# A change to a kernel

A Trainium2 kernel in raw Bass. Each change is traced through the code before it is run; then its result is given, and at the end why.

## The inputs

From the reference program:

~~~python
kernel_name = 'mk_adj_ffn_d2_adj_r2_33fd1d'
~~~

The reference program's inputs, by name, type and shape:

~~~text
x: float32 [128, 64, 128]
adj: float32 [128, 64, 64]
L0_gnn_weight: float32 [128, 128]
L0_gnn_bias: float32 [128]
L0_ffn_ln1_w: float32 [128]
L0_ffn_ln2_w: float32 [128]
L0_ffn_wq: float32 [128, 128]
L0_ffn_wk: float32 [64, 128]
L0_ffn_wv: float32 [64, 128]
L0_ffn_wo: float32 [128, 128]
L0_ffn_router_w: float32 [8, 128]
L0_ffn_w1: float32 [8, 341, 128]
L0_ffn_w2: float32 [8, 128, 341]
L0_ffn_w3: float32 [8, 341, 128]
L1_gnn_weight: float32 [128, 128]
L1_gnn_bias: float32 [128]
L1_ffn_router_w1: float32 [128, 64]
L1_ffn_router_b1: float32 [64]
L1_ffn_router_w2: float32 [64, 6]
L1_ffn_router_b2: float32 [6]
L1_ffn_expert_w1: float32 [6, 128, 128]
L1_ffn_expert_b1: float32 [6, 128]
L1_ffn_expert_w2: float32 [6, 128, 128]
L1_ffn_expert_b2: float32 [6, 128]
L1_ffn_expert_w3: float32 [6, 128, 128]
L1_ffn_expert_b3: float32 [6, 128]
~~~

## The kernel

This version passes the check below. Parts that the changes do not touch are left out, as marked.

~~~python
from contextlib import ExitStack
import numpy as np
import concourse.bass as bass
from concourse import mybir
P = 128
NB, NN, C = 128, 64, 128
TOK = NB * NN
TG = 4
GT = TG * P
NG = TOK // GT
GR = GT // NN
NH, HD = 4, 32
NE0, HID = 8, 341
# ... lines 14 to 16 left out
R = 2 * P
MB = TOK // R
REG = MB + 1
DUM = NE0 * REG
NBLK = (2 * TOK + NE0 * (R - 1)) // R
NDUM = NE0
ROWS = (DUM + NDUM) * R
# ... lines 24 to 47 left out
class Steps:
    def __init__(self, sem, names):
        self.sem, self.names = sem, names.split()
    def at(self, name, g):
        return g * len(self.names) + (self.names.index(name) + 1)
def signals(sem, names):
    return {n: sem(n) for n in names.split()}
# ... lines 55 to 58 left out
def build(nc, x, adj_t, gnn0_w, gnn0_b, ln1, ln2, wqkv, wo, router0, w13, w2, gnn1_w, gnn1_b,
# ... lines 60 to 63 left out
    V, S, T, G = nc.vector, nc.scalar, nc.tensor, nc.gpsimd
    SCALE = float(HD) ** -0.5
    slots_in = nc.dram_tensor("slots_in", (ROWS, C), f32, kind="Internal").ap()
    deg_dram = nc.dram_tensor("deg_dram", (TOK,), f32, kind="Internal").ap()
    slots_out = nc.dram_tensor("slots_out", (NBLK * R, C), f32, kind="Internal").ap()
    gates_dram = [nc.dram_tensor(f"gates_dram{i}", (NE1, GT), f32, kind="Internal").ap() for i in range(2)]
    def first(g):
        return isinstance(g, int) and g == 0
    def two_tiles(row):
        return slots_in[bass.ds(row, R), :].rearrange("(t p) c -> p t c", p=P)
    with ExitStack() as whole:
# ... lines 75 to 78 left out
        sb, sem = sb_in(whole), sem_in(whole)
        all_banks = whole.enter_context(nc.psum_tensor("banks", [P, 8 * 512], f32))
        banks = [all_banks[:, i * 512:(i + 1) * 512] for i in range(8)]
# ... lines 82 to 84 left out
        base_all, f2_all = sb("base_all", [P, NG * TG, C]), sb("f2_all", [P, NG * TG, C])
# ... lines 86 to 89 left out
        w2_sb = sb("w2_sb", [P, NE0 * KC * C])
        deg_all, deg_t, ld_deg = sb("deg_all", [P, NG * TG]), sb("deg_t", [NG * TG, P]), sem("ld_deg")
        table, due = sb("table", [1, 2, NBLK], i32), sb("due", [1, 8], i32)
        top_all = sb("top_all", [P, NG * TG, 8])
        flat = [sb(f"flat{i}", [P, TG, C]) for i in range(2)]
        zrow, slot_now0 = sb("zrow", [P, C]), [sb(f"slot_now{i}", [P, 2 * TG], u32) for i in range(2)]
        zero_fill, zero_fill2 = sem("zero_fill"), sem("zero_fill2")
# ... lines 97 to 102 stand in the diff
            adjn, halves = sb("adjn", [P, NG * TG, NN]), sb("halves", [P, 23])
            one_raw, one2, gb2 = sb("one_raw", [NN, P]), sb("one2", [NN, P], f32r), sb("gb2", [NN, P], f32r)
            rw, wq = sb("rw", [P, NE0]), sb("wq", [P, 512 + NN + NE0])
            trib, oneb = sb("trib", [P, P], bf16), sb("oneb", [P, P], bf16)
            identb, maskb = sb("identb", [P, P], bf16), sb("maskb", [P, NN], bf16)
            xn, tT, yn, yT, junk = (sb(n, [P, TG, C]) for n in ("xn", "tT", "yn", "yT", "junk"))
            adjt = [sb(f"adjt{i}", [P, TG, C]) for i in range(2)]
            hp = [sb(f"hp{i}", [P, TG, C]) for i in range(4)]
            hT = sb("hT", [P, GT])
            qk_cos, qk_sin, qk_rot = (sb(n, [P, 2, GT]) for n in ("qk_cos", "qk_sin", "qk_rot"))
            v_diag = sb("v_diag", [P, GR, 2, 66])
            sc, pr = sb("sc", [P, TG, NH, NN]), sb("pr", [P, TG, NH, NN])
            prT = sb("prT", [P, 2, TG, P])
            mhalf = sb("mhalf", [P, NG * TG])
            st_a, mv_a = sb("st_a", [P, NG * TG, 6]), sb("mv_a", [P, NG * TG, 2])
            var_a, rs_a, nm_a = (sb(n, [P, NG * TG]) for n in ("var_a", "rs_a", "nm_a"))
# ... lines 119 to 125 stand in the diff
            oh, ohr = ([sb(f"{n}{i}", [P, TG, 2, 8]) for i in range(2)] for n in ("oh", "ohr"))
            sel_all = sb("sel_all", [P, NG + 1, TG + 1, 8], bf16)
            full, cnti = sb("full", [1, 8]), sb("cnti", [P, 8], i32)
            LN = ((0,), (1,), (2, 3), (4, 5, 6), (7, 8, 9), (10, 11, 12), (13, 14, 15))
# ... lines 130 to 136 stand in the diff
            B_SC, B_PRT, B_Y, B_YT = 4, (6, 7), (0, 1), 1
            B_WO, B_RANK, B_COUNT = (0, 1), 4, 5
            B_DEG = 2
            Q_AT = 0
            DEEP = 7
            def in_order(*lists):
                for names in lists:
                    steps = Steps(sem("at_" + names.split()[0]), names)
                    for n in steps.names:
                        at[n], step_of[n] = steps.sem, steps
            def upto(n, groups):
# ... lines 148 to 154 stand in the diff
            def tiles(a, g):
                return a[:, g * TG:(g + 1) * TG]
            def two_banks(a, b, n):
                lo, hi = min(a, b), max(a, b)
                return all_banks[:, :].rearrange("p (b c) -> p b c", b=8)[:, lo:hi + 1:hi - lo, 0:n]
            wo_out = two_banks(B_WO[0], B_WO[1], 2 * (C + NE0)).rearrange("p j (t c) -> p j t c", t=2)
            y_out = two_banks(B_Y[0], B_Y[1], 2 * NH * 33).rearrange("p j (n e) -> p j n e", e=33)
            scored = all_banks[:, B_SC * 512:(B_SC + NH) * 512].rearrange("p (h c) -> p h c", h=NH)[:, :, 0:TG * NN].rearrange("p h (t s) -> p h t s", t=TG)
            with nc.Block() as block:
                @block.sync
                def _(sp):
                    def load_x(b):
                        for g in LN[b]:
                            sp.dma_start(base_all[:, g * TG:(g + 1) * TG, :], x[g * GT:(g + 1) * GT, :].rearrange("(t p) c -> p t c", p=P)).then_inc(ld_x[b], 16)
                    def load_adj(g):
                        if g < 2:
                            sp.wait_ge(zeroed, g + 1)
                        else:
                            sp.wait_ge(at["gnnT"], upto("gnnT", g - 1))
                        rows = adj_t[g * GT:(g + 1) * GT, :].rearrange("(t b m) n -> b m t n", b=2, m=NN)
# ... lines 175 to 177 left out
                    sp.dma_start(cst[:, :], consts).then_inc(ld_cst, 16)
                    load_adj(0)
                    load_x(1)
                    for dst, src in ((wq[:, 0:512 + NN], wqkv), (rw[:, :], router0), (wo_sb[:, 0:C], wo)):
                        sp.dma_start(dst, src).then_inc(ld_w, 16)
# ... lines 183 to 186 left out
                    sp.dma_start(w2_sb[:, :], w2).then_inc(ld_w2, 16)
                    sp.wait_ge(zeroed, 3)
                    for k in range(NDUM):
                        sp.dma_start(two_tiles((DUM + k) * R), zrow[:, :].unsqueeze(1).broadcast_to([P, 2, C])).then_inc(zero_fill, 16)
                    load_adj(3)
                    load_x(4)
                    for e in range(NE0):
                        sp.dma_start(two_tiles(e * REG * R), zrow[:, :].unsqueeze(1).broadcast_to([P, 2, C])).then_inc(zero_fill, 16)
# ... lines 195 to 197 left out
                    for g in range(5, NG):
                        load_adj(g)
                        if g == 8:
                            sp.dma_start(adjn[:, :, :], adj_t.rearrange("(t p) n -> p t n", p=P)).then_inc(ld_adjn, 16)
# ... lines 202 to 212 stand in the diff
                        G.memset(adjt[i][:, :, :], 0.0).then_inc(zeroed, 1)
                        if i == 0:
                            G.memset(mhalf[:, :], -0.5).then_inc(pool_w, 1)
                            G.memset(one_raw[:, :], 0.0).then_inc(pool_w, 1)
                            G.memset(halves[:, :], 0.0).then_inc(pool_w, 1)
                    G.memset(zrow[:, :], 0.0).then_inc(zeroed, 1)
                    pool.wait_ge(pool_w, 3)
                    pool.wait_ge(zeroed, 3)
                    G.memset(one_raw[0:1, :], 1.0).then_inc(pool_w, 1)
                    pool.wait_ge(pool_w, 4)
                    G.memset(halves[0:NN, 7:8], 1.0).then_inc(pool_w, 1)
                    pool.wait_ge(pool_w, 5)
                    G.memset(one_raw[NN // 2:NN // 2 + 1, :], 1.0).then_inc(pool_w, 1)
                    pool.wait_ge(pool_w, 6)
                    G.memset(halves[NN:P, 15:16], 1.0).then_inc(pool_w, 1)
                    pool.wait_ge(pool_w, 7)
                    G.memset(sel_all[:, 0, TG, :], 0.0).then_inc(pool_w, 1)
                    G.memset(v_diag[:, :, :, :], 0.0).then_inc(pool_w, 1)
                    pool.wait_ge(pool_w, 9)
                    G.memset(v_diag[0:NN, :, :, 32:33], 1.0).then_inc(pool_w, 1)
                    pool.wait_ge(pool_w, 10)
                    G.memset(v_diag[NN:P, :, :, 65:66], 1.0).then_inc(pool_w, 1)
                    pool.wait_ge(pool_w, 11)
                    def ln_pow(bs):
                        for b in bs:
                            pool.wait_ge(at["ln_var"], upto("ln_var", b + 1))
                            s = slice(LN[b][0] * TG, (LN[b][-1] + 1) * TG)
                            G.tensor_tensor(rs_a[:, s], var_a[:, s], mhalf[:, s], ALU.pow).then_inc(at["ln_pow"], 1)
                    def rstd1(g):
                        if g is not None:
                            pool.wait_ge(at["var1"], upto("var1", g + 1))
                            G.tensor_tensor(rs_b[:, g, :, :], var_b[:, g, :, :], mhalf[:, 0:2 * TG].rearrange("p (k t) -> p k t", k=2), ALU.pow).then_inc(at["rstd1"], 1)
                    def rms(g):
                        if g is not None:
# ... lines 247 to 253 stand in the diff
                                pool.wait_ge(at["flat"], upto("flat", g + 1))
                                pool.wait_ge(at["slot"], upto("slot", g + 1))
                            G.indirect_dma_start(
                                out=slots_in, out_offset=bass.IndirectOffsetOnAxis(ap=slot_now0[g % 2][:, n:n + 1], axis=0),
                                in_=flat[g % 2][:, n // 2, :], in_offset=None, bounds_check=ROWS - 1).then_inc(scattered[g % 2], 16)
                    def body(g, new):
                        ln_pow(new)
                        scatter(2, g[6])
                        scatter(5, g[6])
                        rms(g[5])
# ... lines 264 to 266 left out
                        rstd1(g[1])
# ... lines 268 to 272 left out
                def _(act):
                    for dst, src in ((gw[:, :], gnn0_w), (gb[:, :], gnn0_b.partition_broadcast(P)), (ln[:, 0:1], ln1), (ln[:, 1:2], ln2)):
                        act.dma_start(dst, src).then_inc(ld_v, 16)
                    S.preload_act_table(ACT.Exp)
                    def xn_(g):
                        if g is not None:
                            act.wait_ge(at["ln_nm"], upto("ln_nm", [b for b in range(len(LN)) if g in LN[b]][0] + 1))
                            if exists(g - 1):
                                act.wait_ge(at["gnnT"], upto("gnnT", g))
# ... lines 282 to 284 left out
                            last.then_inc(at["xn"], 1)
                    def tT_(g):
                        if g is not None:
                            act.wait_ge(at["gnnT"], upto("gnnT", g + 1))
                            if exists(g - 1):
                                act.wait_ge(at["gnn"], upto("gnn", g))
                            S.activation(tT[:, :, :], banks[B_GNNT][:, :], ACT.Copy).then_inc(at["tT"], 1)
                    def hp_(g):
                        if g is not None:
                            act.wait_ge(at["nmr"], upto("nmr", g + 1))
                            if exists(g - 4):
                                act.wait_ge(at["hT"], upto("hT", g - 3))
                                act.wait_ge(at["f2"], upto("f2", g - 3))
# ... lines 298 to 300 left out
                            last.then_inc(at["hp"], 1)
                    def hTc(g):
                        if g is not None:
                            act.wait_ge(at["hT"], upto("hT", g + 1))
                            if exists(g - 1):
                                act.wait_ge(at["v"], upto("v", g))
                            S.activation(hT[:, :], banks[B_HT][:, :], ACT.Copy).then_inc(at["hTc"], 1)
                    def vd(g):
                        if g is not None:
# ... lines 310 to 317 left out
                            S.activation(vg[0:NN, :, 0, :, 0:32], vp[0:NN], ACT.Copy)
                            S.activation(vg[NN:P, :, 0, :, 33:65], vp[0:NN], ACT.Copy)
                            S.activation(vg[0:NN, :, 1, :, 0:32], vp[NN:P], ACT.Copy)
                            S.activation(vg[NN:P, :, 1, :, 33:65], vp[NN:P], ACT.Copy).then_inc(at["vd"], 1)
                    def exp(g):
                        if g is not None:
                            act.wait_ge(at["sub"], upto("sub", g + 1))
                            if exists(g - 1):
                                act.wait_ge(at["prT"], upto("prT", g))
                            S.activation(pr[:, :, :, :], sc[:, :, :, :], ACT.Exp, scale=SCALE).then_inc(at["exp"], 1)
                    def prTc(g):
                        if g is not None:
                            act.wait_ge(at["prT"], upto("prT", g + 1))
                            if exists(g - 1):
                                act.wait_ge(at["y"], upto("y", g))
                            S.activation(prT[:, :, :, :].rearrange("p k t c -> p k (t c)"), two_banks(B_PRT[0], B_PRT[1], 512), ACT.Copy).then_inc(at["prTc"], 1)
                    def yTc(g):
                        if g is not None:
                            act.wait_ge(at["yT"], upto("yT", g + 1))
                            if exists(g - 1):
                                act.wait_ge(at["wo"], upto("wo", g))
                            S.activation(yT[:, :, :], banks[B_YT][:, :], ACT.Copy).then_inc(at["yTc"], 1)
                    def ssq(g):
                        if g is not None:
                            act.wait_ge(at["f2"], upto("f2", g + 1))
                            for t in range(TG):
                                n = g * TG + t
# ... lines 345 to 351 stand in the diff
                            for t in range(TG):
                                n = g * TG + t
# ... lines 354 to 375 stand in the diff
                def _(dve):
                    def bias_rows():
                        dve.wait_ge(ld_v, 16 * 4)
# ... lines 379 to 383 left out
                    def weights():
                        dve.wait_ge(ld_w, 16 * 3)
                        dve.wait_ge(ld_cst, 16)
# ... lines 387 to 389 left out
                        V.tensor_copy(oneb[:, :], cst[:, C_ONE:C_ONE + P]).then_inc(dve_w, 1)
# ... lines 391 to 394 left out
                    def router_rows():
                        dve.wait_ge(pe_t, 2)
                        V.tensor_copy(wo_sb[:, C:C + NE0], banks[5][:, P:P + NE0]).then_inc(dve_w, 1)
# ... lines 398 to 410 left out
                    def ln_nm(bs):
                        for b in bs:
                            dve.wait_ge(at["ln_pow"], upto("ln_pow", b + 1))
                            s = slice(LN[b][0] * TG, (LN[b][-1] + 1) * TG)
                            V.scalar_tensor_tensor(nm_a[:, s], mv_a[:, s, 0], -1.0, rs_a[:, s], ALU.mult, ALU.mult).then_inc(at["ln_nm"], 1)
                    def x1_(g):
                        if g is not None:
                            dve.wait_ge(at["gnn"], upto("gnn", g + 1))
# ... lines 419 to 506 left out
                            V.tensor_scalar(tiles(ssv, g), tiles(ss, g), 1.0 / C, 1e-6, ALU.mult, ALU.add).then_inc(at["ssv"], 1)
# ... lines 508 to 538 left out
                    def ssum(g):
# ... lines 540 to 570 left out
                    def scale_top(g0, g1):
                        dve.wait_ge(at["dtop"], upto("dtop", g1))
                        dve.wait_ge(at["rms"], upto("rms", g1))
                        s = slice(g0 * TG, g1 * TG)
                        V.tensor_tensor(top_all[:, s, :], top_all[:, s, :], rr2[:, s].unsqueeze(2).broadcast_to([P, (g1 - g0) * TG, 8]), ALU.mult).then_inc(dve_w, 1)
                    def body(g, new):
# ... lines 577 to 599 left out
                        if g[5] == NG - 1:
                            ssum(g[5])
# ... lines 602 to 615 left out
                        if g[6] == NG - 4:
                            scale_top(0, NG - 4)
                    sweep(body)
                    n = [0]
                    def link(ins):
# ... lines 621 to 627 stand in the diff
                    link(V.scalar_tensor_tensor(fill[:, :], banks[B_COUNT][0:1, 0:8], float(R), cst[0:1, C_BASE:C_BASE + 8], ALU.max, ALU.add))
                    link(V.tensor_scalar(cnti[:, :], banks[B_COUNT][:, 0:8], 1.0, float(R - 1), ALU.max, ALU.add))
# ... lines 630 to 635 stand in the diff
                        if g is not None:
                            if exists(g - 3):
                                pe.wait_ge(at["vd"], upto("vd", g - 2))
                                pe.wait_ge(at["vl"], upto("vl", g - 2))
                            elif exists(g - 1):
                                pe.wait_ge(at["tT"], upto("tT", g))
                            pe.wait_ge(ld_adj[g % 2], (g // 2 + 1) * 32)
                            pe.wait_ge(at["xn"], upto("xn", g + 1))
                            for t in range(TG):
                                last = T.matmul(banks[B_GNNT][:, t * P:(t + 1) * P], xn[:, t, :], adjt[g % 2][:, t, :], start=True, stop=True)
                            last.then_inc(at["gnnT"], 1)
                    def gnn(g):
                        if g is not None:
# ... lines 649 to 652 left out
                            if g == 0:
                                pe.wait_ge(ld_v, 16 * 4)
                                pe.wait_ge(dve_w, 3)
                            pe.wait_ge(at["tT"], upto("tT", g + 1))
                            T.matmul(banks[B_GNN][:, :], one2[0:NN // 2 + 1, :], gb2[0:NN // 2 + 1, :].unsqueeze(1).broadcast_to([NN // 2 + 1, TG, P]),
                                     start=True, stop=False)
                            for t in range(TG):
                                last = T.matmul(banks[B_GNN][:, t * P:(t + 1) * P], tT[:, t, :], gw[:, :], start=False, stop=t == TG - 1)
                            last.then_inc(at["gnn"], 1)
                    def hT_(g):
                        if g is not None:
# ... lines 664 to 667 left out
                            pe.wait_ge(at["hp"], upto("hp", g + 1))
                            for t in range(TG):
                                last = T.transpose(banks[B_HT][:, t * P:(t + 1) * P], hp[g % 4][:, t, :], ident)
                            last.then_inc(at["hT"], 1)
                    def project(g, n, bank, done):
                        pe.wait_ge(at["hTc"], upto("hTc", g + 1))
                        if g == 0:
                            pe.wait_ge(dve_w, 5)
                        T.matmul(banks[bank][:, :], wq[:, n * P:(n + 1) * P], hT[:, :], start=True, stop=True).then_inc(done, 1)
                    def pq(g):
# ... lines 678 to 683 left out
                    def pqs(g):
                        if g is not None:
                            project(g, 1, B_PQS, at["pqs"])
                    def pk(g):
# ... lines 688 to 693 left out
                    def pks(g):
# ... lines 695 to 711 left out
                    def scores(g):
# ... lines 713 to 738 left out
                    def y(g):
                        if g is not None:
                            if exists(g - 1):
                                pe.wait_ge(at["f2"], upto("f2", g))
                                pe.wait_ge(at["lg"], upto("lg", g))
                            if exists(g - 1):
                                pe.wait_ge(at["f2"], upto("f2", g))
                                pe.wait_ge(at["lg"], upto("lg", g))
                            pe.wait_ge(at["prTc"], upto("prTc", g + 1))
                            pe.wait_ge(at["vd"], upto("vd", g + 1))
# ... lines 749 to 755 left out
                    def yT_(g):
                        if g is not None:
                            pe.wait_ge(at["yn"], upto("yn", g + 1))
                            for t in range(TG):
                                last = T.transpose(banks[B_YT][:, t * P:(t + 1) * P], yn[:, t, :], ident)
                            last.then_inc(at["yT"], 1)
                    def wo_(g):
                        if g is not None:
                            if g == 0:
                                pe.wait_ge(dve_w, 11)
                            pe.wait_ge(at["yTc"], upto("yTc", g + 1))
                            w = C + NE0
                            for t in range(TG):
                                last = T.matmul(banks[B_WO[t // 2]][:, t % 2 * w:(t % 2 + 1) * w], yT[:, t, :], wo_sb[:, :], start=True, stop=True)
                            last.then_inc(at["wo"], 1)
                    def rank_(g):
                        if g is not None:
# ... lines 773 to 780 left out
                            else:
                                pe.wait_ge(at["ssum"], upto("ssum", g))
                            pe.wait_ge(at["sel"], upto("sel", g + 1))
                            bank = banks[B_RANK]
                            T.matmul(bank[:, 0:TG * 8], trib[:, :], sel_all[:, g, 0:TG, :].rearrange("p t e -> p (t e)"), start=True, stop=False)
                            T.matmul(bank[:, 0:TG * 8], oneb[:, :], sel_all[:, g, TG:TG + 1, :].broadcast_to([P, TG, 8]), start=False, stop=False)
                            for t in range(TG - 1):
# ... lines 788 to 796 stand in the diff
                            T.transpose(banks[5][:, 0:P], wo_sb[:, 0:C], ident).then_inc(pe_t, 1)
# ... lines 798 to 810 stand in the diff
                            router_of_wo(1)
# ... lines 812 to 833 stand in the diff
                        if g[1] is not None and g[1] < 2:
                            opening(10)
                        if g[1] == 0:
                            router_of_wo(0)
                    pe.wait_ge(zeroed, 3)
                    opening(14)
                    pe.wait_ge(ld_cst, 16)
# ... lines 841 to 848 stand in the diff
            widths = (P, P, HIDP - 2 * P)
            xT_hi, xT_lo = sb("xT_hi", [P, 2, R], f32r), sb("xT_lo", [P, 2, R], f32r)
            w_hi, w_lo = sb("w_hi", [P, 2, 2 * HIDP], f32r), sb("w_lo", [P, 2, 2 * HIDP], f32r)
# ... lines 852 to 871 left out
            deg = [sb(f"deg{i}", [P, TG]) for i in range(2)]
            f3_hi = [sb(f"f3_hi{i}", [P, GT], f32r) for i in range(2)]
            f3_lo = [sb(f"f3_lo{i}", [P, GT], f32r) for i in range(2)]
            gate_bc = [f2_all[:, i * NE1 * TG:(i + 1) * NE1 * TG, :].rearrange("p (n t) c -> p n (t c)", n=NE1) for i in range(2)]
            ew1 = gate_bc[0][:, :, :].rearrange("p n t -> p (n t)")[:, 0:NE1 * C]
            x2a, x2, xn, xb, tT, f3, ob = (sb(n, [P, TG, C]) for n in ("x2a", "x2", "xn_c", "xb_c", "tT_c", "f3", "ob"))
# ... lines 878 to 893 left out
            z, zr, pk, dp, ep, e1 = sb("z_c", [P, TG]), sb("zr", [P, TG]), sb("pk", [P, TG, 2]), sb("dp", [P, TG]), sb("ep", [P, TG]), sb("e1", [P, TG])
# ... lines 895 to 903 left out
            ld_w, ld_adj = sem("ld_w1"), [sem(f"ld_adj_c{i}") for i in range(2)]
# ... lines 905 to 965 left out
            def pair(g, p):
                return (g // 2 + 1) * 16 if isinstance(g, int) else (g - p) * 8 + 16
            def stream(g, t):
                return base_all[:, bass.ds(g * TG + t, 1), :].rearrange("p o c -> p (o c)")
            with nc.Block() as block:
                @block.sync
                def _(sp):
                    row_reg = nc.alloc_register(mybir.EngineType.SP, "row")
                    def row_of(k):
                        sp.reg_load(row_reg, table[0:1, 1, bass.ds(k, 1)])
                        return sp.snap(row_reg, min_val=0, max_val=ROWS - R)
                    exp_reg = nc.alloc_register(mybir.EngineType.SP, "expert")
                    def expert_of(k):
                        sp.reg_load(exp_reg, table[0:1, 0, bass.ds(k, 1)])
                        return sp.snap(exp_reg, min_val=0, max_val=NE0 - 1)
                    def weights_of(e, k, u):
                        if live_prior(k, 4):
                            sp.wait_ge(w_lo_done, k - 3)
# ... lines 984 to 991 stand in the diff
                            else:
                                if isinstance(k, int) and k == NE0:
# ... lines 994 to 1004 stand in the diff
                        if live(k, 7):
                            sp.wait_ge(y_copied, k - 6)
                            sp.dma_start(slots_out[bass.ds((k - 7) * R, R), :].rearrange("(t p) c -> p t c", p=P),
                                         ys[:, (u - 7) % 2, :, :]).then_inc(st[(u - 7) % 2], 16)
                    def lda(g, p):
                        if g is not None:
# ... lines 1011 to 1014 left out
                            src = adj_t[bass.ds(g * GT, GT), :].rearrange("(t b m) n -> b m t n", b=2, m=NN)
# ... lines 1016 to 1027 left out
                    def store(g):
                        if g is not None:
                            sp.wait_ge(at["ob"], g + 1)
                            sp.dma_start(out[bass.ds(g * GT, GT), :].rearrange("(t p) c -> p t c", p=P), ob[:, :, :]).then_inc(stored, 16)
# ... lines 1032 to 1036 left out
                    def zero_rows(e):
                        row = sp.value_load(fill[0:1, e:e + 1], min_val=0, max_val=ROWS - R)
                        sp.dma_start(two_tiles(row), zrow[:, :].unsqueeze(1).broadcast_to([P, 2, C])).then_inc(zero_fill, 16)
                    def block_and_adj(k, u):
                        block_of(k, u)
# ... lines 1042 to 1047 stand in the diff
                    sweep(sp, body)
# ... lines 1049 to 1055 stand in the diff
                                in_=flat[1][:, n // 2, :], in_offset=None, bounds_check=ROWS - 1).then_inc(scattered[1], 16)
                            if n in (1, 3):
                                G.memset(adjt[n // 2][:, :, :], 0.0).then_inc(zeroed, 1)
                            elif n == 5:
                                G.memset(gate[:, :, :], 0.0).then_inc(zeroed, 1)
                    def weights():
                        G.memset(mhalf[:, :], -0.5).then_inc(padded, 1)
                        G.memset(rb2[:, :], -1e30).then_inc(zeroed, 1)
                        G.memset(eb3[:, :], 0.0).then_inc(zeroed, 1)
                        for i in range(2):
                            G.memset(gateS[i][:, :].bitcast(f32), 0.0).then_inc(zeroed, 1)
# ... lines 1067 to 1069 left out
                        for dst, src in ((gw[:, :], gnn1_w), (gb[:, :], gnn1_b.partition_broadcast(P)), (rw1[:, 0:RH], r1_w1), (rw1[:, RH:P], r1_w1),
# ... lines 1071 to 1078 left out
                            pool.dma_start(dst, src).then_inc(ld_w, 16)
                        pool.wait_ge(degrees, 1)
                        G.tensor_tensor(deg_all[:, :], deg_all[:, :], mhalf[:, :], ALU.pow).then_inc(prepared, 1)
                        pool.wait_ge(ld_w, 16 * NW)
                        for high, w in ((ew1_hi, ew1), (rw1_hi, rw1), (eb3_hi, eb3)):
                            G.tensor_copy(high[:, :], w[:, :]).then_inc(prepared, 1)
                        pool.wait_ge(prepared, 4)
                        for low, w, high in ((ew1_lo, ew1, ew1_hi), (rw1_lo, rw1, rw1_hi), (eb3_s, eb3, eb3_hi)):
                            G.tensor_tensor(low[:, :], w[:, :], high[:, :].bitcast(f32), ALU.subtract).then_inc(prepared, 1)
                        pool.wait_ge(prepared, 7)
                        G.tensor_copy(eb3_s[0:16, :], eb3_hi[0:16, :].bitcast(f32)).then_inc(prepared, 1)
                        pool.wait_ge(prepared, 8)
                    def gt(n, g, p):
                        if g is not None:
                            if n == 0:
# ... lines 1094 to 1101 left out
                                G.tensor_tensor(spare[:, :], mhalf[:, 0:1], mhalf[:, 0:1], ALU.add).then_inc(at["held"], 1)
# ... lines 1103 to 1106 left out
                            G.indirect_dma_start(out=rows[p][:, n, :], out_offset=None, in_=slots_out[0:filled(g) * R, :],
                                                 in_offset=bass.IndirectOffsetOnAxis(ap=slot_now[p][:, n:n + 1], axis=0),
                                                 bounds_check=filled(g) * R - 1).then_inc(gathered[p], 16)
                    def xb_(g):
                        if g is not None:
# ... lines 1112 to 1114 left out
                            G.tensor_tensor(xb[:, :, :], x2[:, :, :], gb[:, :].unsqueeze(1).broadcast_to([P, TG, C]), ALU.add).then_inc(at["xb"], 1)
                    def rstd0(g):
                        if g is not None:
                            pool.wait_ge(at["var0"], g + 1)
                            if has(g - 1):
                                pool.wait_ge(at["scale"], g)
                            G.tensor_tensor(rs_a[:, :], var_a[:, :], mhalf[:, 0:TG], ALU.pow).then_inc(at["rstd0"], 1)
                    def rstd1(g):
                        if g is not None:
# ... lines 1124 to 1126 left out
                            G.tensor_tensor(rs_b[:, :], var_b[:, :], mhalf[:, 0:TG], ALU.pow).then_inc(at["rstd1"], 1)
                    def body(g, p):
                        gt(7, g[1], p[1])
                        if isinstance(g[0], int) and g[0] == 2:
                            for n in range(4):
                                gt(n, 2, p[0])
                            rstd1(0)
# ... lines 1134 to 1137 left out
                        else:
                            rstd1(g[2])
                            gt(0, g[0], p[0])
                            gt(1, g[0], p[0])
                            xb_(g[1])
                            gt(2, g[0], p[0])
                            rstd0(g[1])
                            gt(3, g[0], p[0])
# ... lines 1146 to 1160 stand in the diff
                            act.wait_ge(h_done, k - 1)
                            act.wait_ge(w_lo_done, k - 1)
                        S.activation(w_hi[:, u % 2, :], w_raw[:, u, :], ACT.Copy).then_inc(w_hi_done, 1)
# ... lines 1164 to 1169 stand in the diff
                                act.wait_ge(h_done, k - 1)
                            S.activation(xT_hi[:, u % 2, :], banks[0][:, 0:R], ACT.Copy, scale=ln[:, 1:2]).then_inc(hi_done, 1)
                        if live(k, 1):
                            par = (u - 1) % 2
                            act.wait_ge(first_done, k)
                            if live_prior(k, 3):
                                act.wait_ge(prod_done, k - 2)
                            S.activation(act1[:, par, 0:2, :].rearrange("p c r -> p (c r)"), banks[1 + 3 * par][:, :], ACT.Silu).then_inc(silu_done, 1)
                            act.wait_ge(rest_done, k)
# ... lines 1179 to 1184 stand in the diff
                            reused(act, "b", n, g)
                            S.activation(h1[n % 3][:, :], banks[B_A[n]][:, :], ACT.Relu, bias=eb1[:, n:n + 1]).then_inc(per["ra"].sem, 1)
                    def rb(n, g):
                        if g is not None:
                            act.wait_ge(per["b"].sem, per["b"].at(f"b{n}", g))
                            reused(act, "m", n, g)
                            S.activation(h2[n % 3][:, :], banks[B_B[n]][:, :], ACT.Relu, bias=eb2[:, n:n + 1]).then_inc(per["rb"].sem, 1)
                    def tT_(g):
                        if g is not None:
                            act.wait_ge(at["aT"], g + 1)
                            if has(g - 1):
                                act.wait_ge(at["gnn"], g)
                            S.activation(tT[:, :, :], banks[B_AT][:, :], ACT.Copy).then_inc(at["tT"], 1)
                    def hi(g, p):
                        if g is not None:
# ... lines 1200 to 1202 left out
                            S.activation(f3_hi[p][:, :], banks[B_F3T][:, :], ACT.Copy).then_inc(at["hi"], 1)
                    def rhr(g):
                        if g is not None:
# ... lines 1206 to 1208 left out
                            S.activation(rhT[:, :], banks[B_RH][:, :], ACT.Relu, bias=rb1[:, :]).then_inc(at["rhr"], 1)
                    def etop_(g):
                        if g is not None:
                            act.wait_ge(router.sem, router.at("dtop", g))
                            if has(g - 1):
                                act.wait_ge(router.sem, router.at("pk", g - 1))
                            S.activation(etop[:, :, :], dtop[:, :, :], ACT.Exp).then_inc(at["etop"], 1)
                    def ep_(g):
                        if g is not None:
# ... lines 1218 to 1220 left out
                            S.activation(ep[:, :], dp[:, :], ACT.Exp).then_inc(at["ep"], 1)
                    def gTc(g, p):
                        if g is not None:
# ... lines 1224 to 1230 left out
                            S.activation(gateS[p][0:24, :], banks[B_GATET][0:24, :], ACT.Copy).then_inc(at["gTc"], 1)
# ... lines 1232 to 1263 left out
                def _(dve):
# ... lines 1265 to 1332 left out
                                V.tensor_copy(tT[:, t, :], banks[0][:, R:R + P]).then_inc(tile_tT if t < TG - 1 else at["tT"], 1)
# ... lines 1334 to 1424 left out
                    def scale(g, p):
# ... lines 1426 to 1428 left out
                            V.tensor_tensor(xscale[:, :], rs_a[:, :], deg_all[:, bass.ds(g * TG, TG)], ALU.mult).then_inc(at["scale"], 1)
# ... lines 1430 to 1538 left out
                            dve.wait_ge(router.sem, router.at("pk", g))
# ... lines 1540 to 1699 left out
                def _(pe):
# ... lines 1701 to 1715 left out
                            T.matmul(banks[0][:, R + P:R + 2 * P], tT[:, t - 1, :], gw[:, :], start=True, stop=True).then_inc(tile_gnn if t < TG else at["gnn"], 1)
# ... lines 1717 to 1765 left out
                    def fill_up(n):
                        for k in range(n):
                            T.matmul(banks[3][:, 0:2 * P], ident, cst[:, 0:2 * P], start=True, stop=True)
# ... lines 1769 to 1777 left out
                    def gnn(g):
# ... lines 1779 to 1882 left out
                    def body(g, p):
# ... lines 1884 to 1887 left out
                        gnn(later(g[0], 1))
# ... lines 1889 to 1907 left out
                        c(0, g[1])
                        a(1, g[0], p[0])
                    def block_and_first(k, u):
# ... lines 1911 to 1917 stand in the diff
    a = {k: np.ascontiguousarray(v) for k, v in inp.items()}
    half = HD // 2
    def swapped(w):
# ... lines 1921 to 1924 left out
    w13 = np.zeros((C, NE0, 2, HIDP), np.float32)
    w13[:, :, 0, :HID] = a["L0_ffn_w1"].transpose(2, 0, 1)
    w13[:, :, 1, :HID] = a["L0_ffn_w3"].transpose(2, 0, 1)
    w2 = np.zeros((NE0, KC * P, C), np.float32)
# ... lines 1929 to 1931 left out
    return dict(
# ... lines 1933 to 1937 left out
        wo=a["L0_ffn_wo"].T, router0=a["L0_ffn_router_w"].T,
        w13=w13.reshape(C, -1), w2=w2.reshape(NE0, KC, P, C).transpose(2, 0, 1, 3).reshape(P, -1),
# ... lines 1940 to 1957 left out
~~~

## The check

Each version is built for the chip and then run in the instruction-level simulator with its race detector on. The run must end, and the outputs must be finite and agree with the reference within bounds. A version can fail by a data race, a semaphore race, a deadlock, NaN or inf, wrong values, a read of memory that it has not written, or a refusal by the build. The simulator fills memory that was never written with NaN and refuses most reads of bytes that still belong to an earlier tile. The race detector takes semaphore waits and drains, with what follows from them, as order. Queue order serves between TensorE's matmuls and transposes, except in the row-tile case below; on another engine it does not order a compute instruction's write after an earlier compute instruction's read, whatever the distance. It also counts as data races, when nothing orders them, two engines on one PSUM bank and 32-partition quadrant, reads included; two matmuls from different row tiles of one tiling mode into one bank and quadrant; and two Pool instructions in which different Q7 cores both read or both write the same 16 partitions, the cores being counted from each operand's start partition. A wait on an engine's compute instruction covers its earlier compute instructions. Most reads of SBUF or PSUM bytes last written under another tensor's name are refused, padding included.

## Change 1, to the kernel above

~~~diff
--- before.py
+++ after.py
@@ -97,6 +97,8 @@
         scattered = [sem(f"scattered{i}") for i in range(2)]
         fill = sb("fill", [1, 8], i32)
         slots_f, nblk = sb("slots_f", [P, NG, 2 * TG]), sb("nblk", [P, 8])
+        rr2, deg_raw, deg_out, flat_last = sb("rr2", [P, NG * TG]), sb("deg_raw", [16, GT]), sem("deg_out"), sem("flat_last")
+        REST14 = (4, 2, 5, 1, 7)
         with ExitStack() as ctx:
             sb, sem = sb_in(ctx), sem_in(ctx)
             gw, gb, wo_sb, wo_n = sb("gw", [P, C]), sb("gb", [P, C]), sb("wo_sb", [P, C + NE0]), sb("wo_n", [P, C])
@@ -119,7 +121,7 @@
             st_b, mv_b = sb("st_b", [P, NG * TG, 6]), sb("mv_b", [P, NG * TG, 2])
             var_b, rs_b = sb("var_b", [P, NG, 2, TG]), sb("rs_b", [P, NG, 2, TG])
             nmr, inv_h, ratio = (sb(n, [P, NG * TG]) for n in ("nmr", "inv_h", "ratio"))
-            ss, ssv, rr2 = (sb(n, [P, NG * TG]) for n in ("ss", "ssv", "rr2"))
+            ss, ssv = (sb(n, [P, NG * TG]) for n in ("ss", "ssv"))
             mx, rden = sb("mx", [P, NH, TG]), sb("rden", [P, TG, NH])
             v_logits, lg, top, rank = ([sb(f"{n}{i}", [P, TG, 8]) for i in range(2)] for n in ("v_logits", "lg", "top", "rank"))
             topi, topf = [sb(f"topi{i}", [P, TG, 8], u32) for i in range(2)], [sb(f"topf{i}", [P, TG, 2]) for i in range(2)]
@@ -130,7 +132,7 @@
             LN_AT = (0, 1, 2, 3, 5, 6, 7)
             ld_x = [sem(f"ld_x{b}") for b in range(len(LN))]
             ld_adj = [sem(f"ld_adj{i}") for i in range(2)]
-            ld_w, ld_w2, ld_v, ld_cst, ld_adjn, deg_out = (sem(n) for n in ("ld_w", "ld_w2", "ld_v", "ld_cst", "ld_adjn", "deg_out"))
+            ld_w, ld_w2, ld_v, ld_cst, ld_adjn = (sem(n) for n in ("ld_w", "ld_w2", "ld_v", "ld_cst", "ld_adjn"))
             zeroed, dve_w, pool_w, dve_t, pe_t = (sem(n) for n in ("zeroed", "dve_w", "pool_w", "dve_t", "pe_t"))
             B_GNNT, B_GNN, B_HT, B_V = 3, 2, 2, 3
             B_PQ, B_PQS, B_PK, B_PKS = 4, 2, 5, 3
@@ -148,7 +150,7 @@
                 return step_of[n].at(n, groups - 1)
             at, step_of = {}, {}
             in_order("ln_st ln_mv ln_var ln_nm", "mv1 var1 nmr inv ratio", "max sub", "lg top topi topf oh sel rk ohr", "slotf slot dtop", "qks qkc qkr vl", "x1 st1",
-                     "pqs pks pq", *"ln_pow xn gnnT tT gnn rstd1 hp hT hTc pk v vd scores exp prT prTc y rden yn yT yTc wo f2 ssq ssv rms flat ssum rank deg degc".split())
+                     "pqs pks pq", *"ln_pow xn gnnT tT gnn rstd1 hp hT hTc pk v vd scores exp prT prTc y rden yn yT yTc wo f2 ssq ssv rms flat ssum rank deg".split())
             def sweep(body):
                 for i in range(NG + DEEP):
                     body([i - k if 0 <= i - k < NG else None for k in range(DEEP + 1)], [b for b in range(len(LN)) if LN_AT[b] == i])
@@ -202,11 +204,6 @@
                     for e in range(4):
                         sp.dma_start(w_raw[:, e, :], w13[:, e * 2 * HIDP:(e + 1) * 2 * HIDP]).then_inc(ld_wr[e], 16)
                     sp.wait_ge(ld_w2, 16)
-                    sp.wait_ge(at["degc"], upto("degc", 1))
-                    for b in range(2):
-                        sp.dma_start(deg_dram.rearrange("(j t b n) -> b j t n", t=8, b=2, n=NN)[b], xn[8 * b:8 * b + 8, :, :].rearrange("j a (t n) -> j (a t) n", n=NN)).then_inc(deg_out, 16)
-                    sp.wait_ge(deg_out, 32)
-                    sp.dma_start(deg_t[:, :], deg_dram.rearrange("(t p) -> t p", p=P)).then_inc(ld_deg, 16)
                 @block.gpsimd
                 def _(pool):
                     for i in range(2):
@@ -247,7 +244,7 @@
                             pool.wait_ge(at["ssv"], upto("ssv", g + 1))
                             G.tensor_tensor(tiles(rr2, g), tiles(ssv, g), mhalf[:, 0:TG], ALU.pow).then_inc(at["rms"], 1)
                     def scatter(n, g):
-                        if g is not None and g < NG - 1:
+                        if g is not None and g < NG - 1 and not (g == NG - 2 and n in REST14):
                             if n == 0:
                                 if g == 0:
                                     pool.wait_ge(zero_fill, 16 * (NDUM + NE0))
@@ -345,7 +342,7 @@
                                 last = S.activation(junk[:, t, :], f2_all[:, n, :], ACT.Square, accum_out=ss[:, n:n + 1])
                             last.then_inc(at["ssq"], 1)
                     def flat_(g):
-                        if g is not None:
+                        if g is not None and g < NG - 1:
                             act.wait_ge(at["rms"], upto("rms", g + 1))
                             if exists(g - 2):
                                 act.wait_ge(scattered[g % 2], 16 * 2 * TG * (g // 2))
@@ -354,22 +351,22 @@
                                 last = S.activation(flat[g % 2][:, t, :], f2_all[:, n, :], ACT.Copy, scale=rr2[:, n:n + 1])
                             last.then_inc(at["flat"], 1)
                     def degc():
-                        act.wait_ge(at["gnnT"], upto("gnnT", NG))
                         act.wait_ge(at["deg"], upto("deg", 1))
-                        S.activation(xn[0:16, :, :].rearrange("p t c -> p (t c)"), banks[B_DEG][0:16, :], ACT.Copy).then_inc(at["degc"], 1)
+                        S.activation(deg_raw[:, :], banks[B_DEG][0:16, :], ACT.Copy)
                     def body(g, new):
                         hTc(g[5])
                         tT_(g[3])
                         exp(g[6])
                         hp_(g[4])
                         ssq(g[7])
+                        if g[7] == NG - 1:
+                            degc()
                         prTc(g[6])
                         xn_(g[2])
                         flat_(g[7])
                         vd(g[5])
                         yTc(g[6])
                     sweep(body)
-                    degc()
                     act.wait_ge(dve_w, 13)
                     S.activation(top_all[:, :, :], top_all[:, :, :], ACT.Exp)
                 @block.vector
@@ -621,7 +618,6 @@
                         n[0] += 1
                         ins.then_inc(dve_t, 1)
                         dve.wait_ge(dve_t, n[0])
-                    scale_top(NG - 4, NG)
                     dve.wait_ge(pe_t, 3)
                     link(V.tensor_scalar(full[:, :], banks[B_COUNT][0:1, 8:16], float(R), -16.0 * 2 * TG, ALU.is_ge, ALU.mult))
                     link(V.tensor_scalar(due[:, :], full[:, :], 16.0 * TG * NG, None, ALU.add))
@@ -630,6 +626,7 @@
                     link(V.tensor_scalar(cnti[:, :], cnti[:, :], 8, None, ALU.arith_shift_right))
                     link(V.tensor_copy(nblk[:, :], cnti[:, :]))
                     link(V.tensor_copy(table[:, 0, 0:8], cst[0:1, C_IOTA:C_IOTA + 8]))
+                    scale_top(NG - 4, NG)
                 @block.tensor
                 def _(pe):
                     def gnnT(g):
@@ -788,9 +785,9 @@
                                 last = T.matmul(bank[:, (t + 1) * 8:TG * 8], oneb[:, :],
                                                 sel_all[:, g, t:t + 1, :].broadcast_to([P, TG - 1 - t, 8]), start=False, stop=t == TG - 2)
                             last.then_inc(at["rank"], 1)
-                    def opening(n):
+                    def opening(n, bank=B_SC):
                         for k in range(n):
-                            T.matmul(banks[B_SC][:, 0:P], zrow[:, :], zrow[:, :], start=True, stop=True)
+                            T.matmul(banks[bank][:, 0:P], zrow[:, :], zrow[:, :], start=True, stop=True)
                     def router_of_wo(step):
                         if step == 0:
                             pe.wait_ge(ld_w, 16 * 3)
@@ -798,13 +795,13 @@
                         else:
                             pe.wait_ge(dve_w, 10)
                             T.matmul(banks[5][:, P:P + NE0], wo_n[:, :], wq[:, 512 + NN:], start=True, stop=True).then_inc(pe_t, 1)
-                    def deg_(j0):
+                    def deg_(j0, j1):
                         if j0 == 0:
                             pe.wait_ge(at["qks"], upto("qks", NG))
                             pe.wait_ge(ld_adjn, 16)
-                        for j in range(j0, j0 + 2):
+                        for j in range(j0, j1):
                             last = T.matmul(banks[B_DEG][0:16, :], halves[:, 7 - j:23 - j], adjn[:, 8 * j:8 * j + 8, :].rearrange("p t n -> p (t n)"), start=j == 0, stop=j == 7)
-                        if j0 == 6:
+                        if j1 == 8:
                             last.then_inc(at["deg"], 1)
                     def body(g, new):
                         if g[3] == 0:
@@ -812,22 +809,22 @@
                         pk(g[4])
                         prT_(g[5])
                         if g[5] == NG - 1:
-                            deg_(0)
+                            deg_(1, 3)
                         v(g[4])
                         gnn(g[2])
                         rank_(g[6])
                         y(g[5])
                         if g[5] == NG - 1:
-                            deg_(2)
+                            deg_(3, 5)
                         scores(g[4])
                         hT_(g[3])
                         yT_(g[5])
-                        if g[5] == NG - 1:
-                            deg_(4)
+                        if g[4] == NG - 1:
+                            deg_(0, 1)
                         gnnT(g[1])
                         wo_(g[5])
                         if g[5] == NG - 1:
-                            deg_(6)
+                            deg_(5, 8)
                         pqs(g[3])
                         pks(g[3])
                         pq(g[3])
@@ -841,8 +838,9 @@
                     sweep(body)
                     pe.wait_ge(at["sub"], upto("sub", NG))
                     pe.wait_ge(at["ssum"], upto("ssum", NG))
-                    T.matmul(banks[B_COUNT][:, 8:16], oneb[:, :], sel_all[:, NG - 1, TG, :], start=True, stop=True)
+                    T.matmul(banks[B_COUNT][:, 8:16], oneb[:, :], sel_all[:, NG - 2, TG, :], start=True, stop=True)
                     T.matmul(banks[B_COUNT][:, 0:8], oneb[:, :], sel_all[:, NG, TG, :], start=True, stop=True).then_inc(pe_t, 1)
+                    opening(6, B_PRT[0])
         with ExitStack() as ctx:
             sb, sem = sb_in(ctx), sem_in(ctx)
             xs, ys = sb("xs", [P, 4, 2, C]), sb("ys", [P, 2, 2, C])
@@ -984,8 +982,6 @@
                             sp.dma_start(w_raw[:, u, :], w13[:, bass.ds(e * (2 * HIDP), 2 * HIDP)]).then_inc(ld_wr[u], 16)
                     def block_of(k, u):
                         if live(k, 0):
-                            if isinstance(k, int) and k == 0:
-                                sp.wait_ge(scattered[0], 16 * TG * NG)
                             if isinstance(k, int) and k < NE0:
                                 value = sp.value_load(due[0:1, k:k + 1], min_val=16 * 2 * TG * (NG // 2 - 1), max_val=16 * TG * NG)
                                 row = k * REG * R
@@ -994,11 +990,13 @@
                                     sp.wait_ge(tabled, TABLE + 2)
                                     sp.wait_ge(zero_fill, 16 * (NDUM + NE0 + NE0 // 2))
                                     sp.wait_ge(zero_fill2, 16 * (NE0 // 2))
+                                    sp.wait_ge(scattered[0], 16 * TG * NG)
                                     sp.wait_ge(scattered[1], 16 * TG * NG)
                                 row = row_of(k)
                             if live_prior(k, 4):
                                 sp.wait_ge(xT_done, k - 3)
                             if isinstance(k, int) and k < NE0:
+                                sp.wait_ge(scattered[0], value)
                                 sp.wait_ge(scattered[1], value)
                             sp.dma_start(xs[:, u, :, :], slots_in[bass.ds(row, R), :].rearrange("(t p) c -> p t c", p=P)).then_inc(ld[u], 16)
                             weights_of(k if isinstance(k, int) and k < NE0 else expert_of(k), k, u)
@@ -1042,6 +1040,12 @@
                         if isinstance(k, int) and k in (3, 5):
                             zero_rows(k - 3)
                             zero_rows(k - 2)
+                        if isinstance(k, int) and k == 4:
+                            for b in range(2):
+                                sp.dma_start(deg_dram.rearrange("(j t b n) -> b j t n", t=8, b=2, n=NN)[b], deg_raw[8 * b:8 * b + 8, :].rearrange("j (t n) -> j t n", n=NN)).then_inc(deg_out, 16)
+                        if isinstance(k, int) and k == 6:
+                            sp.wait_ge(deg_out, 32)
+                            sp.dma_start(deg_t[:, :], deg_dram.rearrange("(t p) -> t p", p=P)).then_inc(ld_deg, 16)
                         if isinstance(k, int) and LOOPED < k <= LOOPED + 2:
                             lda(k - LOOPED - 1, k - LOOPED - 1)
                     blocks(sp, block_and_adj, 7)
@@ -1049,7 +1053,12 @@
                     sp.wait_ge(stored, 16 * NG)
                 @block.gpsimd
                 def _(pool):
-                    def last_group():
+                    def last_groups():
+                        for n in REST14:
+                            G.indirect_dma_start(
+                                out=slots_in, out_offset=bass.IndirectOffsetOnAxis(ap=slot_now0[0][:, n:n + 1], axis=0),
+                                in_=flat[0][:, n // 2, :], in_offset=None, bounds_check=ROWS - 1).then_inc(scattered[0], 16)
+                        pool.wait_ge(flat_last, 1)
                         for n in range(2 * TG):
                             G.indirect_dma_start(
                                 out=slots_in, out_offset=bass.IndirectOffsetOnAxis(ap=slot_now0[1][:, n:n + 1], axis=0),
@@ -1146,15 +1155,21 @@
                             gt(4, g[0], p[0])
                             gt(5, g[0], p[0])
                             gt(6, g[0], p[0])
-                    last_group()
+                    last_groups()
                     weights()
                     sweep(pool, body)
                 @block.scalar
                 def _(act):
                     S.preload_act_table(ACT.Silu)
-                    for e in range(NE0 // 2, NE0):
+                    def zero_rows(e):
                         row = act.value_load(fill[0:1, e:e + 1], min_val=0, max_val=ROWS - R)
                         act.dma_start(two_tiles(row), zrow[:, :].unsqueeze(1).broadcast_to([P, 2, C])).then_inc(zero_fill2, 16)
+                    def last_flat():
+                        act.wait_ge(scattered[1], 16 * 2 * TG * (NG // 2 - 1))
+                        for t in range(TG):
+                            n = (NG - 1) * TG + t
+                            last = S.activation(flat[1][:, t, :], f2_all[:, n, :], ACT.Copy, scale=rr2[:, n:n + 1])
+                        last.then_inc(flat_last, 1)
                     def weight_hi(k, u):
                         act.wait_ge(ld_wr[u], quarter(k, u))
                         if live_prior(k, 2):
@@ -1164,6 +1179,7 @@
                     def block_of(k, u):
                         if isinstance(k, int) and k == 0:
                             weight_hi(0, 0)
+                            last_flat()
                         if live(k, 0):
                             act.wait_ge(xT_done, k + 1)
                             if live_prior(k, 2):
@@ -1179,6 +1195,8 @@
                             S.activation(act1[0:widths[2], par, 2, :], banks[2 + 3 * par][0:widths[2], 0:R], ACT.Silu).then_inc(silu_rest, 1)
                         if live(k + 1, 0):
                             weight_hi(k + 1, (u + 1) % 4)
+                        if isinstance(k, int) and 1 <= k <= NE0 // 2:
+                            zero_rows(NE0 // 2 + k - 1)
                     def ra(n, g):
                         if g is not None:
                             act.wait_ge(per["a"].sem, per["a"].at(f"a{n}", g))
@@ -1911,7 +1929,7 @@
                         if isinstance(k, int) and k == NBLK + 1:
                             f3T(0)
                         block_of(k, u)
-                    fill_up(8)
+                    fill_up(5)
                     blocks(pe, block_and_first, 2)
                     sweep(pe, body)
 def laid_out(inp):
~~~

### Trace

1. The hunks, in order:
   - `rr2`, `deg_raw [16, GT]`, `deg_out` and `flat_last` join the outer scope, with `REST14 = (4, 2, 5, 1, 7)`. `rr2` and `deg_out` leave the inner scope.
   - `degc` leaves the ordered names.
   - SP loses the degree round trip in block one.
   - `scatter` skips REST14 for group 14, and `flat_` skips group 15.
   - `degc` writes `deg_raw` at `g[7] == NG - 1`.
   - `scale_top(NG - 4, NG)` moves behind the links.
   - `opening` takes a bank, and `deg_` takes a range with its first matmul one trip earlier.
   - The count of `full` reads `sel_all` row NG-2, and `opening(6, B_PRT[0])` is appended.
   - In block two, SP waits on both `scattered` semaphores, and the degree DMAs sit at k = 4 and 6.
   - Pool issues the rest of group 14, then group 15. ACT gets `last_flat` and spreads `zero_rows`. `fill_up` goes to 5.

2. Constants: TOK = 8192, GT = 512, NG = 16, TG = 4, R = 256, NE0 = 8. Each group makes 8 scatters of 16. A full `scattered[i]` is 16*4*16 = 1024.

3. Are all eight scatters of group 14 issued exactly once? Block one keeps n = 0, 3, 6 and `last_groups` issues 4, 2, 5, 1, 7. The union is 0..7 with no repeat. `scattered[0]` reaches 7*128 + 3*16 + 5*16 = 1024, and `scattered[1]` reaches 896 + 128 = 1024. The kept n = 0 carries the waits. The counts close.

4. Can the register wait of 896 be met by the wrong increments? For `scattered[0]`, group 14's scatters follow `flat` 14. That waits `scattered[g % 2]` at 16*8*7 = 896, so all of groups 0..12 even have landed before any increment of group 14. For `scattered[1]`, group 15 waits `flat_last`, and `last_flat` waits 16*8*(8-1) = 896. No later increment can fill in for an earlier one. The Trainium skill's DMA page warns of exactly that sharing of a semaphore by DMAs in flight; here both points of 896 are separated.

5. Does `full` match that wait? `sel_all[:, 0, TG]` is zero and row NG is the total, so row g counts groups below g. Row 14 counts groups 0..13. If that is at least 256, `due` is 1024-128 = 896, which is groups 0..12 even and 1..13 odd. That is groups 0..13 exactly. Otherwise both waits are 1024. Leaving row 15 in place would have been wrong; row 14 fits. The first R slots of an expert are therefore in place before `xs` is loaded. The k = NE0 branch waits 1024 on both, so dropping the k = 0 wait loses nothing.

6. Group 15's `flat` now runs in block two. It reads `f2_all` tiles 60..63 and `rr2`.
   - `rms` 16 is awaited by `scale_top`, and the block end follows. `rr2` is outer, so its bytes keep their name.
   - Does something overwrite `f2_all` first? `ew1` lies in the first NE1*C floats of the alias, far below tile 60 (float 7680) for any NE1 that lets two `gate_bc` fit. `gate_bc[1]` is filled from gates in the final sweep. The blocks before it need `hi_done` from ACT, which is issued after `last_flat`.
   - `flat[1]` is rewritten only after 896, when group 13's reads are over.
   - Pool needs `flat_last`; ACT needs `weight_hi(0, 0)` from a load already issued, then 896. No cycle.

7. Degrees in PSUM, bank 2, which is also B_GNN, B_HT and B_PQS. `deg_(0, 1)` comes at i = 19 (g[4] = 15). In that trip g[3] and g[2] are None, so `hT_`, `pqs` and `gnn` do not write bank 2. The last `pqs` was at i = 18. The wait `at["qks"]` for 16 groups covers its reader. Could that wait stop the PE? `qks` 15 needs only projections already issued, so nothing in trip 19 after the wait feeds it. At i = 20 come (1,3), (3,5), (5,8). j runs 0..7 in order, start at 0, stop at 7, and `j1 == 8` increments `deg` once. Other matmuls between them use banks 0, 1, 3, 4 to 7, and the has_written bits belong to a bank, so the sum survives. `adjn` is awaited at j0 = 0, the first reader.

8. `degc` runs on ACT at i = 22, waiting on `deg`. After `deg` no PE write goes to bank 2: rank uses 4, count 5, `opening(6, 6)` bank 6. `deg_raw` holds 16 partitions by 512, all written. Its activation has no increment of its own, but ACT continues with instructions and the block ends, as with the final Exp on `top_all` read in the next block. The DMA views are [8, 8, 64] on both sides. `deg_out` 32 is awaited before the read of `deg_dram`.

9. The late opening in bank 6: `scored` covers banks 4..7, whose readers end at `sub` 16, awaited. `prTc` 16 read banks 6 and 7, and `y` waited for it. DVE reads bank 5 meanwhile, a different bank. `zrow` is written. No collision.

10. `scale_top` after the links: ACT waits `dve_w` 13 and gets it later, while DVE waits nothing from ACT after `ssq`. The links never read `top_all` or `rr2`. The move is harmless.

11. ACT `zero_rows` at k = 1..4 gives e = 4..7, so `zero_fill2` reaches 64 = 16*4. SP asks for it at k = 8, when blocks 0..7 have been loaded; ACT at k = 4 needs `xT_done` 5 and weights of block 5, both available. Rows start at max(count, R) + base, beyond counted slots, so they clash neither with the scatters nor with first-block reads. How `blocks` unrolls for ACT is left out; k up to 8 is tested as an int on SP.

12. Can `ld_deg` at SP k = 6 arrive too late? SP at k = 6 needs `xT_done` 3. A consumer holding PE, ACT or DVE before block 3 would close a cycle. The line that waits `ld_deg` is left out. Pool waits `degrees` in `weights`, but after `last_groups`, and the printed block work does not need Pool further. The printed lines show no cycle.

13. Space: 2 KiB more on every partition in block one for `deg_raw`, and 2.25 KiB in block two with `rr2`. The totals cannot be formed from the printed lines.

14. Weighing up: the riskiest new access is the load of `xs` while groups 14 and 15 are still scattering. It is closed by `sel_all[:, NG - 2, TG, :]` together with the two waits on `value`. What remains is the unseen consumer of `ld_deg`, the unrolling on ACT, and space. The forecast is that the version passes.

Verdict before the run: it passes the check (chance of passing: 77 in 100).

### Result

The version passed the check. It also gave the right result on a Trainium2 chip.

## Why change 1 passed

A near version failed with a data race:

~~~text
PsumBankConflict: PSUM bank conflict (core 0): DVE READ(banks) and the earlier PE WRITE(banks) both use PSUM bank 4, partitions 0-31, and nothing orders them: the earlier instruction is PE instruction #1556 and engine DVE is only synchronized with PE instructions through #1548.
Prior Instruction I-4989 :  PE Matmult out=[dt.float32@banks_set+2048:[[4096, 128], [1, 128]]] in=[dt.float32@zrow_set:[[128, 128], [1, 128]], dt.float32@zrow_set:[[128, 128], [1, 128]]] start_tensor_calc=True stop_tensor_calc=True tile_size=(128, 128) tile_position=(0, 0) 
[cut]
~~~

From that version to this one:

~~~diff
--- before.py
+++ after.py
@@ -786,7 +786,7 @@
                                                 sel_all[:, g, t:t + 1, :].broadcast_to([P, TG - 1 - t, 8]), start=False, stop=t == TG - 2)
                             last.then_inc(at["rank"], 1)
-                    def opening(n):
+                    def opening(n, bank=B_SC):
                         for k in range(n):
-                            T.matmul(banks[B_SC][:, 0:P], zrow[:, :], zrow[:, :], start=True, stop=True)
+                            T.matmul(banks[bank][:, 0:P], zrow[:, :], zrow[:, :], start=True, stop=True)
                     def router_of_wo(step):
                         if step == 0:
@@ -841,5 +841,5 @@
                     T.matmul(banks[B_COUNT][:, 8:16], oneb[:, :], sel_all[:, NG - 2, TG, :], start=True, stop=True)
                     T.matmul(banks[B_COUNT][:, 0:8], oneb[:, :], sel_all[:, NG, TG, :], start=True, stop=True).then_inc(pe_t, 1)
-                    opening(6)
+                    opening(6, B_PRT[0])
         with ExitStack() as ctx:
             sb, sem = sb_in(ctx), sem_in(ctx)
~~~

The riskiest spot is the appended `opening(6, B_PRT[0])`: six matmuls whose results nobody needs, issued after PE's last waits on `sub` and `ssum`.

They write bank 6. Its old readers are finished: `sub` NG is awaited for the scores in banks 4 to 7, and `prTc` 16 was awaited by `y` of group 15. No later DVE read of bank 6 is printed.

The near version called `opening(6)`, so `B_SC`, bank 4, which is also `B_RANK`. `rank_` of group 15 is issued at trip 21, whereas `ssum` of group 15 belongs to trip 20. Neither final wait covers DVE's read of that rank, which DVE issues after its `sub` and `ssum` of group 15.

The message names PE #1556, a `zrow` matmul to bank 4, with DVE synchronized only through #1548. If waits are not numbered, 1548 + 2 count matmuls + 6 openings = 1556, so #1548 is likely the last rank matmul. The DVE reader is cut, so `rk` is likely, not proven.

The rule is the checker's, in the message, and the Trainium skill's PSUM page: two engines on one bank and quadrant need an order, reads included. That page reports the collision on trn2 as error 1004 with wrong data; the near version on a chip is not run.

The trace in hindsight. Step 9 decided it: `sub` 16 for the scores, and `prTc` 16 before `y`, clear bank 6. It mentioned DVE only on bank 5 and did not look at the rank read of bank 4, the bank where the near version broke and likely the read that met the openings.

Step 7 is false in "Other matmuls between them use banks 0, 1, 3, 4 to 7". Between `deg_(0, 1)` and `deg_(5, 8)` the banks are 0, 1, 4, 6 and 7; `v` (bank 3) of group 15 comes before in trip 19, and the count (bank 5) after the sweep. The conclusion on bank 2 stands.

Steps 11, 12 and 13 rested on left-out lines: ACT's unrolling, the `ld_deg` consumer and the space total. The pass settles them for the build and simulator, and the chip result was right.

To carry over. When filler matmuls are appended after an engine's last waits, list every tensor that shares the chosen PSUM bank and check that a wait on the writing engine covers each one's last reader, including readers of groups issued after the awaited step.
